# A change to a kernel

A Trainium2 kernel in Tile for eight cores. Each change is traced through the code before it is run; then its result is given, and at the end why.

## The inputs

From the reference program:

~~~python
kernel_name = 'mk_adj_preln_d1_adj_r2_1bc152'
_drawn_inputs = setup_float32
def setup_float32(seed: int=0):
    np.random.seed(seed)
    _w = jnp.asarray
    def _rec_inputs():
        import jax
        import jax.numpy as jnp
        _gk = jax.random.key(0)
        x = -0.0002928 + 1 * jax.random.normal(jax.random.fold_in(_gk, 1), (4096, 256), jnp.float32)
        _w = (1.0 + jnp.arange(4096, dtype=jnp.float32)) ** (-0.5)
        _w = _w / _w.mean()
        _pij = jnp.clip(0.00195312 * _w[:, None] * _w[None, :], 0.0, 1.0)
        _a = jax.random.uniform(jax.random.fold_in(_gk, 2), (4096, 4096)) < _pij
        _a = jnp.logical_or(_a, jnp.swapaxes(_a, -1, -2))
        _a = jnp.logical_or(_a, jnp.eye(4096, dtype=bool))
        _af = _a.astype(jnp.float32)
        _af = _af * jax.random.uniform(jax.random.fold_in(_gk, 3), (4096, 4096), jnp.float32, 0.05, 5.41998)
        adj = _af
        return (x, adj)
    x, adj = _rec_inputs()
    def _L0_gnn_setup():
        import jax, jax.numpy as jnp
        import numpy as np
        N = 4096
        D = 256
        key = jax.random.key(0)
        ks = jax.random.split(key, 6)
        s = 1.0 / np.sqrt(D)
        return {'x': jax.random.normal(ks[0], (N, D), jnp.float32), 'spatial_encoding': jax.random.normal(ks[1], (N, N), jnp.float32), 'edge_encoding': jax.random.normal(ks[2], (N, N), jnp.float32), 'Wq': jax.random.normal(ks[3], (D, D), jnp.float32) * s, 'bq': jnp.zeros((D,), jnp.float32), 'Wk': jax.random.normal(ks[4], (D, D), jnp.float32) * s, 'bk': jnp.zeros((D,), jnp.float32), 'Wv': jax.random.normal(ks[5], (D, D), jnp.float32) * s, 'bv': jnp.zeros((D,), jnp.float32)}
    _L0_gnn_all = _L0_gnn_setup()
    _L0_gnn_in = {k: v for k, v in _L0_gnn_all.items() if k in ('Wq', 'bq', 'Wk', 'bk', 'Wv', 'bv')}
    del _L0_gnn_all
    return {'x': x, 'adj': adj, 'L0_gnn_Wq': _L0_gnn_in['Wq'], 'L0_gnn_bq': _L0_gnn_in['bq'], 'L0_gnn_Wk': _L0_gnn_in['Wk'], 'L0_gnn_bk': _L0_gnn_in['bk'], 'L0_gnn_Wv': _L0_gnn_in['Wv'], 'L0_gnn_bv': _L0_gnn_in['bv']}
def setup_float32(seed=0):
    import zlib
    import numpy as np
    out = dict(_drawn_inputs(seed))
    spreads = {'L0_gnn_bq': (0.0, 0.71), 'L0_gnn_bk': (0.0, 0.8), 'L0_gnn_bv': (0.0, 0.1)}
    factors = {}
    for name, (base, spread) in spreads.items():
        noise = np.random.default_rng([zlib.crc32(name.encode()), seed]).standard_normal(out[name].shape)
        drawn = base * np.exp(spread * noise) if base else spread * noise
        out[name] = jnp.asarray(drawn.astype(out[name].dtype))
    for name, factor in factors.items():
        out[name] = (out[name] * factor).astype(out[name].dtype)
    return out
def setup_inputs():
    return {k: jnp.asarray(v).astype(jnp.bfloat16) for k, v in setup_float32(0).items()}
~~~

## The kernel

This version passes the check below.

~~~python
import concourse.bass as bass
from concourse import mybir
from concourse.masks import make_identity
F32 = mybir.dt.float32
BF16 = mybir.dt.bfloat16
U32 = mybir.dt.uint32
ALU = mybir.AluOpType
ACTF = mybir.ActivationFunctionType
AX = mybir.AxisListType
ENG = mybir.EngineType
GROUPS = [list(range(8))]
def input_shard_spec():
    return {}
def kernel(tc, ins, outs):
    nc = tc.nc
    x, adj = ins["x"], ins["adj"]
    Wq, bq, Wk = ins["L0_gnn_Wq"], ins["L0_gnn_bq"], ins["L0_gnn_Wk"]
    Wv, bv = ins["L0_gnn_Wv"], ins["L0_gnn_bv"]
    out = outs[0]
    pid_sp = nc.sync.partition_id()
    def after(one, other):
        tc.add_manual_dep(
            one.ins, other.ins.name,
            mybir.DependencyInfo(mybir.DependencyClass.Sync, mybir.DependencyReason.DATA), reason="dma order",
        )
    with (
        tc.tile_pool(name="const", bufs=1) as cp,
        tc.tile_pool(name="work", bufs=3) as wp,
        tc.tile_pool(name="psS", bufs=3, space=bass.MemoryType.PSUM) as psS,
        tc.tile_pool(name="psO", bufs=1, space=bass.MemoryType.PSUM) as psO,
        tc.tile_pool(name="psM", bufs=1, space=bass.MemoryType.PSUM) as psM,
        tc.manual_schedule(engines={ENG.PE, ENG.Activation, ENG.DVE, ENG.SP}),
    ):
        def big(name):
            return psS.tile([128, 1024], F32, name=name, tag="s")
        def small(name, shape=(128, 4), dt=F32):
            return psM.tile(list(shape), dt, name=name, tag="m")
        wq_sb = cp.tile([128, 2, 256], BF16, name="wq_sb")
        wk_sb = cp.tile([128, 2, 256], BF16, name="wk_sb")
        nc.scalar.dma_start(out=wq_sb[:], in_=Wq[:, :].rearrange("(h p) d -> p h d", p=128))
        nc.scalar.dma_start(out=wk_sb[:], in_=Wk[:, :].rearrange("(h p) d -> p h d", p=128))
        pid_act = nc.scalar.partition_id()
        xq = cp.tile([128, 2, 2, 256], BF16, name="xq")
        xv = x[:, :].rearrange("(a r b i p) d -> b a i r (p d)", a=4, r=8, b=2, i=32, p=2)
        for b in range(2):
            eng, pid = (nc.sync, pid_sp) if b == 0 else (nc.scalar, pid_act)
            eng.dma_start(
                out=xq[:, b].rearrange("q p d -> q (p d)"),
                in_=xv[b][:, :, bass.ds(pid, 1), :].rearrange("a i r e -> a i (r e)"),
            )
        adj_sb = [cp.tile([128, 4, 1024], BF16, name=f"adj{m}") for m in range(4)]
        av = adj[:, :].rearrange("(m r t j) (a k) -> m t a j r k", m=4, r=8, t=4, j=32, a=4)
        def load_adj(m, t, eng=nc.sync, pid=pid_sp):
            return eng.dma_start(
                out=adj_sb[m][:, t, :],
                in_=av[m, t][:, :, bass.ds(pid, 1), :].rearrange("a j r k -> a j (r k)"),
            )
        wv_sb = cp.tile([128, 2, 256], BF16, name="wv_sb")
        brow = cp.tile([1, 256], BF16, name="brow")
        bvb = cp.tile([128, 256], BF16, name="bvb")
        bvb3 = cp.tile([128, 128], BF16, name="bvb3")
        for t in range(3):
            load_adj(0, t)
        nc.gpsimd.dma_start(out=brow[:], in_=bq[:].rearrange("(o d) -> o d", o=1))
        nc.gpsimd.dma_start(out=wv_sb[:], in_=Wv[:, :].rearrange("(h p) d -> p h d", p=128))
        load_adj(0, 3, nc.gpsimd, nc.gpsimd.partition_id())
        eps = cp.tile([128, 1], F32, name="eps")
        nc.vector.memset(eps[:], 1e-5)
        ones = cp.tile([1, 8], BF16, name="ones")
        nc.vector.memset(ones[:], 1.0)
        junk = cp.tile([128, 2], F32, name="junk")
        nc.scalar.activation(out=junk[:, 0:1], in_=eps[:], func=ACTF.Abs_reciprocal_sqrt)
        zeros = cp.tile([128, 512], BF16, name="zeros")
        nc.vector.memset(zeros[:], 0.0)
        warm = psO.tile([128, 512], F32, name="warm", tag="O")
        def keep_busy(n, cols=512):
            for _ in range(n):
                nc.tensor.matmul(warm[:, 0:cols], lhsT=zeros[:, 0:128], rhs=zeros[:, 0:cols], start=True, stop=True)
        keep_busy(9)
        ident = cp.tile([128, 128], BF16, name="ident")
        make_identity(nc, ident[:])
        m2i = cp.tile([4, 4], BF16, name="m2i")
        nc.gpsimd.tensor_scalar(out=m2i[:], in0=ident[0:4, 0:4], scalar1=-2.0, scalar2=None, op0=ALU.mult)
        V_own = cp.tile([128, 4, 2, 129], BF16, name="V_own")
        nc.gpsimd.memset(V_own[:, :, :, 128:129], 1.0)
        xr = cp.tile([128, 3, 256], BF16, name="xr")
        xr3 = cp.tile([128, 2, 128], BF16, name="xr3")
        hT_own = cp.tile([128, 2, 2, 128, 2], BF16, name="hT_own")
        sts, mvs, rss, hns = [], [], [], []
        for b in range(2):
            sts.append(wp.tile([128, 2, 6], F32, name="st", tag="st", bufs=2))
            mvs.append(wp.tile([128, 2, 2], F32, name="mv", tag="mv", bufs=2))
            rss.append(wp.tile([128, 2], F32, name="rs", tag="rs", bufs=2))
            hns.append(wp.tile([128, 2, 256], BF16, name="hn", tag="hn", bufs=2))
        def ln_stats(b, p):
            nc.vector.bn_stats(out=sts[b][:, p, :], in_=xq[:, b, p, :])
        def ln_std(b):
            for p in range(2):
                nc.vector.bn_aggr(out=mvs[b][:, p, :], in_=sts[b][:, p, :])
            nc.scalar.activation(
                out=rss[b][:], in_=mvs[b][:, :, 1], func=ACTF.Abs_reciprocal_sqrt, bias=eps[:], scale=1.0
            )
        def ln_scale(b):
            for p in range(2):
                nc.vector.tensor_scalar(
                    out=hns[b][:, p, :], in0=xq[:, b, p, :], scalar1=mvs[b][:, p, 0:1], scalar2=rss[b][:, p : p + 1],
                    op0=ALU.subtract, op1=ALU.mult,
                )
        def ln_flip(b, p):
            hps = psS.tile([128, 2, 128], BF16, name="hps", tag="s")
            for dh in range(2):
                nc.tensor.transpose(hps[:, dh, :], hns[b][:, p, 128 * dh : 128 * dh + 128], ident[:])
            return nc.scalar.activation(out=hT_own[:, b, :, :, p], in_=hps[:], func=ACTF.Relu)
        bqc = cp.tile([128, 2], BF16, name="bqc")
        bp = cp.tile([128, 2], F32, name="bp")
        ln_stats(0, 0)
        ln_stats(0, 1)
        ln_std(0)
        ln_scale(0)
        ln_stats(1, 0)
        ln_stats(1, 1)
        ln_flip(0, 0)
        ln_flip(0, 1)
        ln_std(1)
        ln_scale(1)
        A = cp.tile([128, 2, 256], BF16, name="A")
        aps = big("aps")
        for mh in range(2):
            for kh in range(2):
                nc.tensor.matmul(
                    aps[:, 256 * mh : 256 * mh + 256], lhsT=wq_sb[:, kh, 128 * mh : 128 * mh + 128],
                    rhs=wk_sb[:, kh, :], start=(kh == 0), stop=(kh == 1),
                )
        bps = small("bps")
        for h in range(2):
            nc.tensor.matmul(
                bps[:, h : h + 1], lhsT=brow[:, 128 * h : 128 * h + 128], rhs=ones[:, 0:1], start=True, stop=True
            )
        nc.scalar.copy(out=A[:].rearrange("d h e -> d (h e)"), in_=aps[:, 0:512])
        keep_busy(3)
        ln_flip(1, 0)
        last_relu = ln_flip(1, 1)
        wvT = cp.tile([128, 2, 256], BF16, name="wvT")
        wps = psS.tile([128, 2, 256], BF16, name="wps", tag="s")
        for vh in range(2):
            for dh in range(2):
                nc.tensor.transpose(
                    wps[:, dh, 128 * vh : 128 * vh + 128], wv_sb[:, vh, 128 * dh : 128 * dh + 128], ident[:]
                )
        nc.scalar.copy(out=wvT[:], in_=wps[:])
        nc.scalar.activation(out=junk[:, 1:2], in_=rss[1][:, 0:1], func=ACTF.Exp)
        nc.vector.tensor_copy(out=bqc[:], in_=bps[:, 0:2])
        bps2 = small("bps2")
        for eh in range(2):
            for kh in range(2):
                nc.tensor.matmul(
                    bps2[:, eh : eh + 1], lhsT=wk_sb[:, kh, 128 * eh : 128 * eh + 128], rhs=bqc[:, kh : kh + 1],
                    start=(kh == 0), stop=(kh == 1),
                )
        nc.vector.tensor_copy(out=bp[:], in_=bps2[:, 0:2])
        qp = cp.tile([128, 2, 2, 128, 2], BF16, name="qp")
        def q_proj(b):
            qps = big("qps")
            for eh in range(2):
                for dh in range(2):
                    nc.tensor.matmul(
                        qps[:, 256 * eh : 256 * eh + 256], lhsT=A[:, dh, 128 * eh : 128 * eh + 128],
                        rhs=hT_own[:, b, dh].rearrange("d c p -> d (c p)"), start=(dh == 0), stop=(dh == 1),
                    )
            for eh in range(2):
                nc.vector.tensor_scalar(
                    out=qp[:, eh, b].rearrange("e c p -> e (c p)"), in0=qps[:, 256 * eh : 256 * eh + 256],
                    scalar1=bp[:, eh : eh + 1], scalar2=1.0 / 32.0, op0=ALU.add, op1=ALU.mult,
                )
        q_proj(0)
        q_proj(1)
        vps = {}
        def v_mul(b):
            vps[b] = small("vps0", (128, 512)) if b == 0 else psO.tile([128, 512], F32, name="vps1", tag="O")
            for p in range(2):
                for dh in range(2):
                    nc.tensor.matmul(
                        vps[b][:, 256 * p : 256 * p + 256], lhsT=hT_own[:, b, dh, :, p], rhs=wvT[:, dh, :],
                        start=(dh == 0), stop=(dh == 1),
                    )
        def v_out(b):
            return nc.scalar.copy(
                out=V_own[:, 2 * b : 2 * b + 2, :, 0:128], in_=vps[b][:].rearrange("q (p c v) -> q p c v", p=2, c=2)
            )
        v_mul(0)
        v_out(0)
        hT = cp.tile([128, 8, 2, 2, 4, 64], BF16, name="hT")
        V = cp.tile([128, 8, 4, 2, 129], BF16, name="V")
        xb = cp.tile([128, 3, 256], F32, name="xb")
        xb3 = cp.tile([128, 2, 128], F32, name="xb3")
        Stile, mxs, Sbs, Ps, PTs, Os = {}, {}, {}, {}, {}, {}
        mps, mr, nps, nm = {}, {}, {}, {}
        def open_group(m):
            if m not in mxs:
                mxs[m] = wp.tile([128, 3, 4], BF16, name="mx", tag="mx", bufs=4)
        def open_sb(m, t):
            if (m, t) not in Sbs:
                Sbs[m, t] = wp.tile([128, 1024], F32, name="sb", tag="sb", bufs=9)
        def qk_bank(m, t, S, rhs):
            c0 = 32 * m + 16 * (t % 2)
            for dh in range(2):
                for a in range(4):
                    nc.tensor.matmul(
                        S[32 * a : 32 * a + 32, :],
                        lhsT=qp[:, dh, t // 2, c0 : c0 + 16, :].rearrange("e c p -> e (c p)"), rhs=rhs(dh, a),
                        start=(dh == 0), stop=(dh == 1), tile_position=(0, 32 * a),
                    )
        pairs = [[(2, 0), (3, 0)], [(0, 1), (1, 1)], [(2, 1), (3, 1)]]
        banks = {}
        def half_bank(t, b):
            if (t, b) not in banks:
                pair = [p for p in pairs if (t, b) in p]
                if pair:
                    S = big("S2")
                    for i, key in enumerate(pair[0]):
                        banks[key] = S[:, 512 * i : 512 * i + 512]
                elif t == 0:
                    banks[t, b] = psO.tile([128, 512], F32, name="S0", tag="O")[:]
                else:
                    banks[t, b] = small("S1", (128, 512))[:]
            return banks[t, b]
        def qk_half(m, t, b):
            qk_bank(m, t, half_bank(t, b), lambda dh, a: hT[:, :, b, dh, a, :])
        def add_half(m, t, b):
            open_group(m)
            open_sb(m, t)
            return nc.vector.tensor_tensor_reduce(
                out=Sbs[m, t][:].rearrange("q (r b c) -> q r b c", r=8, b=2)[:, :, b, :],
                in0=banks[t, b].rearrange("q (r c) -> q r c", r=8),
                in1=adj_sb[m][:, t, :].rearrange("q (r b c) -> q r b c", r=8, b=2)[:, :, b, :],
                scale=1.0, scalar=-3.0e38, op0=ALU.add, op1=ALU.max, accum_out=mxs[m][:, 1 + b, t : t + 1],
            )
        def join_halves(m, t0, t1):
            return nc.vector.tensor_tensor(
                out=mxs[m][:, 0, t0:t1], in0=mxs[m][:, 1, t0:t1], in1=mxs[m][:, 2, t0:t1], op=ALU.max
            )
        def qk(m, t):
            Stile[m, t] = big("S")
            for h in range(2):
                qk_bank(
                    m, t, Stile[m, t][:, 512 * h : 512 * h + 512], lambda dh, a: hT[:, 4 * h : 4 * h + 4, :, dh, a, :]
                )
        def add(m, t):
            open_group(m)
            open_sb(m, t)
            nc.vector.tensor_tensor_reduce(
                out=Sbs[m, t][:], in0=Stile[m, t][:], in1=adj_sb[m][:, t, :],
                scale=1.0, scalar=-3.0e38, op0=ALU.add, op1=ALU.max, accum_out=mxs[m][:, 0, t : t + 1],
            )
        def mx_flip(m, t0, t1):
            mps[m, t0] = small("mps", (4, 128))
            nc.tensor.matmul(
                mps[m, t0][0 : t1 - t0], lhsT=mxs[m][:, 0, t0:t1], rhs=ident[:], start=True, stop=True,
                tile_position=(0, 0),
            )
        def mx_fold(m, t0, t1):
            n = t1 - t0
            mr[m, t0] = wp.tile([4, 32], BF16, name="mr", tag="mr")
            nc.vector.tensor_reduce(
                out=mr[m, t0][0:n], in_=mps[m, t0][0:n].rearrange("t (a j) -> t j a", a=4), axis=AX.X, op=ALU.max
            )
        def mx_back(m, t0, t1):
            n = t1 - t0
            nps[m, t0] = small("nps")
            for a in range(4):
                nc.tensor.matmul(
                    nps[m, t0][32 * a : 32 * a + 32, 0:n], lhsT=mr[m, t0][0:n], rhs=m2i[0:n, 0:n],
                    start=True, stop=True, tile_position=(0, 32 * a),
                )
        def mx_out(m, t0, t1):
            nm[m] = nm.get(m) or wp.tile([128, 4], F32, name="nm", tag="nm", bufs=4)
            nc.scalar.copy(out=nm[m][:, t0:t1], in_=nps[m, t0][:, 0 : t1 - t0])
        def expo(m, t):
            Ps[m, t] = wp.tile([128, 1024], BF16, name="P", tag="P", bufs=6)
            nc.scalar.activation(
                out=Ps[m, t][:], in_=Sbs[m, t][:], func=ACTF.Exp, bias=nm[m][:, t : t + 1], scale=2.0
            )
        def flip(m, t):
            if m not in PTs:
                PTs[m] = cp.tile([128, 16, 4, 32], U32, name=f"PT{m}")
            nc.vector.transpose(
                out=PTs[m][:, :, t, :], in_=Ps[m, t][:].bitcast(U32).rearrange("q (b i) -> q b i", i=32)
            )
        def values(m, ks):
            PTb = PTs[m][:].bitcast(BF16).rearrange("k b t (j p) -> k b t j p", p=2)
            if m not in Os:
                Os[m] = psO.tile([128, 2, 129], F32, name="O", tag="O")
            for k in ks:
                b, r, p = k // 16, (k // 2) % 8, k % 2
                for t in range(4):
                    nc.tensor.matmul(
                        Os[m][32 * t : 32 * t + 32].rearrange("q c v -> q (c v)"), lhsT=PTb[:, 2 * r + b, t, :, p],
                        rhs=V[:, r, 2 * b + p].rearrange("k c v -> k (c v)"),
                        start=(k == 0), stop=(k == 31), tile_position=(0, 32 * t),
                    )
        def values_half(h, ks):
            PTb = PTs[3][:].bitcast(BF16).rearrange("k b t (j p) -> k b (t j) p", p=2)
            if (3, h) not in Os:
                Os[3, h] = psS.tile([128, 129], F32, name="O3", tag="s")
            for k in ks:
                b, r, p = k // 16, (k // 2) % 8, k % 2
                for c in range(2):
                    nc.tensor.matmul(
                        Os[3, h][64 * c : 64 * c + 64, :], lhsT=PTb[:, 2 * r + b, 64 * h : 64 * h + 64, p],
                        rhs=V[:, r, 2 * b + p, c, :], start=(k == 0), stop=(k == 31), tile_position=(0, 64 * c),
                    )
        every = cp.tile([128, 3, 8, 256], BF16, name="every")
        ob = cp.tile([128, 3, 256], BF16, name="ob")
        ri = cp.tile([128, 5], F32, name="ri")
        every3 = cp.tile([64, 2, 8, 256], BF16, name="every3")
        ob3 = cp.tile([128, 2, 128], BF16, name="ob3")
        def recip(m):
            nc.vector.reciprocal(out=ri[:, m : m + 1], in_=Os[m][:, 0, 128:129])
        def norm(m):
            ot = wp.tile([128, 256], F32, name="ot", tag="ot", bufs=2)
            nc.scalar.activation(
                out=ot[:].rearrange("q (c v) -> q c v", c=2), in_=Os[m][:, :, 0:128], func=ACTF.Copy,
                scale=ri[:, m : m + 1],
            )
            nc.gpsimd.tensor_tensor(out=ob[:, m], in0=ot[:], in1=xb[:, m], op=ALU.add)
        def norm_half(h):
            O = Os[3, h]
            nc.vector.reciprocal(out=ri[:, 3 + h : 4 + h], in_=O[:, 128:129])
            nc.vector.scalar_tensor_tensor(
                out=ob3[:, h, :], in0=O[:, 0:128], scalar=ri[:, 3 + h : 4 + h], in1=xb3[:, h, :],
                op0=ALU.mult, op1=ALU.add,
            )
        with tc.collective(replica_groups=GROUPS, shared_outs=[hT[:], V[:]], sems=4) as cc:
            s = cc.sems
            n, trig = [], []
            for b in range(2):
                n.append(cc.remote_dma_broadcast_einops(
                    hT[:, :, b].rearrange("d r h a c -> d r (h a c)"),
                    hT_own[:, b].rearrange("d h c p -> d (h c p)"),
                    remote_sem=s[b], repeat="R p f -> S p R f",
                ))
                trig.append(cc.last_trigger)
            for k in range(2):
                cc.wait_inc(s[k], n[k], acquire=[hT[:, :, k]])
            for t in range(4):
                load_adj(1, t) if t else after(load_adj(1, t), last_relu)
            v_gate = {}
            qk_half(0, 0, 0)
            qk_half(0, 3, 0)
            add_half(0, 0, 0)
            qk_half(0, 2, 0)
            v_mul(1)
            add_half(0, 3, 0)
            qk_half(0, 1, 0)
            v_gate[0] = add_half(0, 2, 0)
            v_gate[1] = v_out(1)
            for b in range(2):
                n.append(cc.remote_dma_broadcast_einops(
                    V[:, :, 2 * b : 2 * b + 2].rearrange("d r m c v -> d r (m c v)"),
                    V_own[:, 2 * b : 2 * b + 2].rearrange("d m c v -> d (m c v)"),
                    remote_sem=s[2 + b], repeat="R p f -> S p R f",
                ))
                trig.append(cc.last_trigger)
                after(trig[-1], v_gate[b])
            qk_half(0, 1, 1)
            add_half(0, 1, 0)
            qk_half(0, 0, 1)
            qk_half(0, 2, 1)
            add_half(0, 0, 1)
            qk_half(0, 3, 1)
            add_half(0, 1, 1)
            qk(1, 2)
            add_half(0, 2, 1)
            add_half(0, 3, 1)
            qk(1, 0)
            adj_gate = join_halves(0, 0, 4)
            after(load_adj(2, 0), adj_gate)
            for t in range(1, 4):
                load_adj(2, t)
            nc.sync.dma_start(
                out=xr[:],
                in_=x[0:3072, :].rearrange("(m r q) d -> q m r d", m=3, r=8)[:, :, bass.ds(pid_sp, 1), :].rearrange(
                    "q m r d -> q (m r) d"
                ),
            )
            nc.sync.dma_start(out=bvb[:], in_=bv[:].rearrange("(o d) -> o d", o=1).to_broadcast([128, 256]))
            for t in range(4):
                load_adj(3, t)
            for c in range(2):
                nc.sync.dma_start(
                    out=xr3[64 * c : 64 * c + 64],
                    in_=x[3072:4096, :].rearrange("(r h q) (c d) -> c q r h d", r=8, h=2, c=2)[c][
                        :, bass.ds(pid_sp, 1)
                    ].rearrange("q r h d -> q (r h) d"),
                )
            nc.sync.dma_start(
                out=bvb3[:], in_=bv[:].rearrange("(c o d) -> c o d", c=2, o=1).to_broadcast([2, 64, 128])
            )
            for k in range(2, 4):
                cc.wait_inc(s[k], n[k], acquire=[V[:, :, 2 * k - 4 : 2 * k - 2]])
        xb_add = nc.gpsimd.tensor_tensor(
            out=xb[:], in0=xr[:], in1=bvb[:].unsqueeze(1).to_broadcast([128, 3, 256]), op=ALU.add
        )
        after(xb_add, trig[3])
        xb3_add = nc.gpsimd.tensor_tensor(
            out=xb3[:], in0=xr3[:], in1=bvb3[:].unsqueeze(1).to_broadcast([128, 2, 128]), op=ALU.add
        )
        after(xb3_add, trig[3])
        with tc.collective(replica_groups=GROUPS, shared_outs=[every[:], every3[:]], sems=5) as cc:
            def send(m):
                n = cc.remote_dma_broadcast_einops(
                    every[:, m], ob[:, m], remote_sem=cc.sems[m], repeat="R p f -> S p R f"
                )
                cc.wait_inc(cc.sems[m], n, acquire=[every[:, m]])
            def send_half(h):
                n = 0
                for c in range(2):
                    n += cc.remote_dma_broadcast_einops(
                        every3[:, h, :, 128 * c : 128 * c + 128], ob3[64 * c : 64 * c + 64, h, :],
                        remote_sem=cc.sems[3 + h], repeat="R p f -> S p R f",
                    )
                cc.wait_inc(cc.sems[3 + h], n, acquire=[every3[:, h]])
            add(1, 2)
            mx_flip(0, 0, 4)
            qk(1, 1)
            mx_fold(0, 0, 4)
            add(1, 0)
            mx_back(0, 0, 4)
            qk(1, 3)
            mx_out(0, 0, 4)
            expo(0, 2)
            add(1, 1)
            qk(2, 0)
            expo(0, 0)
            add(1, 3)
            expo(0, 3)
            flip(0, 0)
            mx_flip(1, 0, 4)
            qk(2, 3)
            expo(0, 1)
            flip(0, 2)
            flip(0, 3)
            qk(2, 1)
            flip(0, 1)
            mx_fold(1, 0, 4)
            values(0, range(0, 4))
            add(2, 1)
            mx_back(1, 0, 4)
            values(0, range(4, 8))
            mx_out(1, 0, 4)
            expo(1, 1)
            values(0, range(8, 12))
            add(2, 0)
            values(0, range(12, 16))
            expo(1, 2)
            values(0, range(16, 20))
            add(2, 3)
            values(0, range(20, 24))
            expo(1, 0)
            qk(2, 2)
            flip(1, 2)
            flip(1, 1)
            expo(1, 3)
            values(0, range(24, 28))
            add(2, 2)
            values(0, range(28, 32))
            qk(3, 1)
            flip(1, 0)
            mx_flip(2, 0, 4)
            recip(0)
            qk(3, 0)
            flip(1, 3)
            norm(0)
            send(0)
            mx_fold(2, 0, 4)
            mx_back(2, 0, 4)
            values(1, range(0, 4))
            add(3, 0)
            mx_out(2, 0, 4)
            expo(2, 1)
            values(1, range(4, 12))
            add(3, 1)
            expo(2, 2)
            values(1, range(12, 20))
            expo(2, 3)
            flip(2, 2)
            values(1, range(20, 24))
            mx_flip(3, 0, 2)
            flip(2, 1)
            values(1, range(24, 28))
            expo(2, 0)
            values(1, range(28, 32))
            flip(2, 3)
            qk(3, 3)
            mx_fold(3, 0, 2)
            flip(2, 0)
            recip(1)
            mx_back(3, 0, 2)
            qk(3, 2)
            norm(1)
            send(1)
            add(3, 3)
            mx_out(3, 0, 2)
            expo(3, 1)
            values(2, range(0, 4))
            add(3, 2)
            values(2, range(4, 8))
            expo(3, 0)
            values(2, range(8, 12))
            mx_flip(3, 2, 4)
            values(2, range(12, 16))
            mx_fold(3, 2, 4)
            flip(3, 0)
            values(2, range(16, 20))
            flip(3, 1)
            mx_back(3, 2, 4)
            values(2, range(20, 24))
            mx_out(3, 2, 4)
            expo(3, 3)
            values(2, range(24, 32))
            expo(3, 2)
            flip(3, 3)
            values_half(0, range(0, 16))
            flip(3, 2)
            values_half(0, range(16, 32))
            values_half(1, range(0, 8))
            norm_half(0)
            send_half(0)
            values_half(1, range(8, 16))
            recip(2)
            norm(2)
            send(2)
            values_half(1, range(16, 32))
            norm_half(1)
            send_half(1)
            for m in range(3):
                nc.sync.dma_start(
                    out=out[1024 * m : 1024 * m + 1024, :].rearrange("(r q) d -> q r d", r=8), in_=every[:, m]
                )
            for h in range(2):
                nc.sync.dma_start(
                    out=out[3072:4096, :].rearrange("(r h q) d -> h q r d", r=8, h=2)[h], in_=every3[:, h]
                )
~~~

## The check

Each version is built for the chip and then run in the instruction-level simulator with its race detector on. The run must end, and the outputs must be finite and agree with the reference within bounds. A version can fail by a data race, a semaphore race, a deadlock, NaN or inf, wrong values, a read of memory that it has not written, or a refusal by the build. The simulator fills memory that was never written with NaN and refuses most reads of bytes that still belong to an earlier tile. Tile gives a tile its slot at its first write; tiles of one tag take their slots in the order in which the code first writes them, while other ready work may be reordered; a deadlock over slots is found when the kernel is built.

## Change 1, to the kernel above

~~~diff
--- before.py
+++ after.py
@@ -61,8 +61,8 @@
         bvb3 = cp.tile([128, 128], BF16, name="bvb3")
         for t in range(3):
             load_adj(0, t)
+        nc.gpsimd.dma_start(out=wv_sb[:], in_=Wv[:, :].rearrange("(h p) d -> p h d", p=128))
         nc.gpsimd.dma_start(out=brow[:], in_=bq[:].rearrange("(o d) -> o d", o=1))
-        nc.gpsimd.dma_start(out=wv_sb[:], in_=Wv[:, :].rearrange("(h p) d -> p h d", p=128))
         load_adj(0, 3, nc.gpsimd, nc.gpsimd.partition_id())
         eps = cp.tile([128, 1], F32, name="eps")
         nc.vector.memset(eps[:], 1e-5)
@@ -83,8 +83,8 @@
         nc.gpsimd.tensor_scalar(out=m2i[:], in0=ident[0:4, 0:4], scalar1=-2.0, scalar2=None, op0=ALU.mult)
         V_own = cp.tile([128, 4, 2, 129], BF16, name="V_own")
         nc.gpsimd.memset(V_own[:, :, :, 128:129], 1.0)
-        xr = cp.tile([128, 3, 256], BF16, name="xr")
-        xr3 = cp.tile([128, 2, 128], BF16, name="xr3")
+        xr = cp.tile([128, 2, 256], BF16, name="xr")
+        xr3 = cp.tile([128, 4, 128], BF16, name="xr3")
         hT_own = cp.tile([128, 2, 2, 128, 2], BF16, name="hT_own")
         sts, mvs, rss, hns = [], [], [], []
         for b in range(2):
@@ -191,8 +191,8 @@
         v_out(0)
         hT = cp.tile([128, 8, 2, 2, 4, 64], BF16, name="hT")
         V = cp.tile([128, 8, 4, 2, 129], BF16, name="V")
-        xb = cp.tile([128, 3, 256], F32, name="xb")
-        xb3 = cp.tile([128, 2, 128], F32, name="xb3")
+        xb = cp.tile([128, 2, 256], F32, name="xb")
+        xb3 = cp.tile([128, 4, 128], F32, name="xb3")
         Stile, mxs, Sbs, Ps, PTs, Os = {}, {}, {}, {}, {}, {}
         mps, mr, nps, nm = {}, {}, {}, {}
         def open_group(m):
@@ -298,22 +298,23 @@
                         rhs=V[:, r, 2 * b + p].rearrange("k c v -> k (c v)"),
                         start=(k == 0), stop=(k == 31), tile_position=(0, 32 * t),
                     )
-        def values_half(h, ks):
-            PTb = PTs[3][:].bitcast(BF16).rearrange("k b t (j p) -> k b (t j) p", p=2)
-            if (3, h) not in Os:
-                Os[3, h] = psS.tile([128, 129], F32, name="O3", tag="s")
+        def values_half(m, h, ks):
+            PTb = PTs[m][:].bitcast(BF16).rearrange("k b t (j p) -> k b (t j) p", p=2)
+            if (m, h) not in Os:
+                pool, tag = (psO, "O") if (m, h) == (2, 0) else (psS, "s")
+                Os[m, h] = pool.tile([128, 129], F32, name="Oh", tag=tag)
             for k in ks:
                 b, r, p = k // 16, (k // 2) % 8, k % 2
                 for c in range(2):
                     nc.tensor.matmul(
-                        Os[3, h][64 * c : 64 * c + 64, :], lhsT=PTb[:, 2 * r + b, 64 * h : 64 * h + 64, p],
+                        Os[m, h][64 * c : 64 * c + 64, :], lhsT=PTb[:, 2 * r + b, 64 * h : 64 * h + 64, p],
                         rhs=V[:, r, 2 * b + p, c, :], start=(k == 0), stop=(k == 31), tile_position=(0, 64 * c),
                     )
-        every = cp.tile([128, 3, 8, 256], BF16, name="every")
-        ob = cp.tile([128, 3, 256], BF16, name="ob")
-        ri = cp.tile([128, 5], F32, name="ri")
-        every3 = cp.tile([64, 2, 8, 256], BF16, name="every3")
-        ob3 = cp.tile([128, 2, 128], BF16, name="ob3")
+        every = cp.tile([128, 2, 8, 256], BF16, name="every")
+        ob = cp.tile([128, 2, 256], BF16, name="ob")
+        ri = cp.tile([128, 6], F32, name="ri")
+        every3 = cp.tile([64, 4, 8, 256], BF16, name="every3")
+        ob3 = cp.tile([128, 4, 128], BF16, name="ob3")
         def recip(m):
             nc.vector.reciprocal(out=ri[:, m : m + 1], in_=Os[m][:, 0, 128:129])
         def norm(m):
@@ -323,11 +324,11 @@
                 scale=ri[:, m : m + 1],
             )
             nc.gpsimd.tensor_tensor(out=ob[:, m], in0=ot[:], in1=xb[:, m], op=ALU.add)
-        def norm_half(h):
-            O = Os[3, h]
-            nc.vector.reciprocal(out=ri[:, 3 + h : 4 + h], in_=O[:, 128:129])
+        def norm_half(m, h):
+            O, u = Os[m, h], 2 * m + h - 4
+            nc.vector.reciprocal(out=ri[:, 2 + u : 3 + u], in_=O[:, 128:129])
             nc.vector.scalar_tensor_tensor(
-                out=ob3[:, h, :], in0=O[:, 0:128], scalar=ri[:, 3 + h : 4 + h], in1=xb3[:, h, :],
+                out=ob3[:, u, :], in0=O[:, 0:128], scalar=ri[:, 2 + u : 3 + u], in1=xb3[:, u, :],
                 op0=ALU.mult, op1=ALU.add,
             )
         with tc.collective(replica_groups=GROUPS, shared_outs=[hT[:], V[:]], sems=4) as cc:
@@ -345,14 +346,15 @@
             for t in range(4):
                 load_adj(1, t) if t else after(load_adj(1, t), last_relu)
             v_gate = {}
+            qk_half(0, 1, 0)
             qk_half(0, 0, 0)
             qk_half(0, 3, 0)
             add_half(0, 0, 0)
             qk_half(0, 2, 0)
+            add_half(0, 1, 0)
             v_mul(1)
-            add_half(0, 3, 0)
-            qk_half(0, 1, 0)
             v_gate[0] = add_half(0, 2, 0)
+            qk(1, 0)
             v_gate[1] = v_out(1)
             for b in range(2):
                 n.append(cc.remote_dma_broadcast_einops(
@@ -362,182 +364,184 @@
                 ))
                 trig.append(cc.last_trigger)
                 after(trig[-1], v_gate[b])
+            add_half(0, 3, 0)
+            qk_half(0, 2, 1)
+            add(1, 0)
+            qk_half(0, 3, 1)
+            qk(1, 2)
+            add_half(0, 3, 1)
+            add_half(0, 2, 1)
             qk_half(0, 1, 1)
-            add_half(0, 1, 0)
+            add(1, 2)
+            qk(1, 1)
+            qk(1, 3)
             qk_half(0, 0, 1)
-            qk_half(0, 2, 1)
+            add_half(0, 1, 1)
+            add(1, 1)
             add_half(0, 0, 1)
-            qk_half(0, 3, 1)
-            add_half(0, 1, 1)
-            qk(1, 2)
-            add_half(0, 2, 1)
-            add_half(0, 3, 1)
-            qk(1, 0)
             adj_gate = join_halves(0, 0, 4)
             after(load_adj(2, 0), adj_gate)
             for t in range(1, 4):
                 load_adj(2, t)
             nc.sync.dma_start(
                 out=xr[:],
-                in_=x[0:3072, :].rearrange("(m r q) d -> q m r d", m=3, r=8)[:, :, bass.ds(pid_sp, 1), :].rearrange(
+                in_=x[0:2048, :].rearrange("(m r q) d -> q m r d", m=2, r=8)[:, :, bass.ds(pid_sp, 1), :].rearrange(
                     "q m r d -> q (m r) d"
                 ),
             )
             nc.sync.dma_start(out=bvb[:], in_=bv[:].rearrange("(o d) -> o d", o=1).to_broadcast([128, 256]))
             for t in range(4):
                 load_adj(3, t)
-            for c in range(2):
-                nc.sync.dma_start(
-                    out=xr3[64 * c : 64 * c + 64],
-                    in_=x[3072:4096, :].rearrange("(r h q) (c d) -> c q r h d", r=8, h=2, c=2)[c][
-                        :, bass.ds(pid_sp, 1)
-                    ].rearrange("q r h d -> q (r h) d"),
-                )
+            for m in range(2):
+                for c in range(2):
+                    nc.sync.dma_start(
+                        out=xr3[64 * c : 64 * c + 64, 2 * m : 2 * m + 2],
+                        in_=x[2048 + 1024 * m : 3072 + 1024 * m, :].rearrange(
+                            "(r h q) (c d) -> c q r h d", r=8, h=2, c=2
+                        )[c][:, bass.ds(pid_sp, 1)].rearrange("q r h d -> q (r h) d"),
+                    )
             nc.sync.dma_start(
                 out=bvb3[:], in_=bv[:].rearrange("(c o d) -> c o d", c=2, o=1).to_broadcast([2, 64, 128])
             )
             for k in range(2, 4):
                 cc.wait_inc(s[k], n[k], acquire=[V[:, :, 2 * k - 4 : 2 * k - 2]])
         xb_add = nc.gpsimd.tensor_tensor(
-            out=xb[:], in0=xr[:], in1=bvb[:].unsqueeze(1).to_broadcast([128, 3, 256]), op=ALU.add
+            out=xb[:], in0=xr[:], in1=bvb[:].unsqueeze(1).to_broadcast([128, 2, 256]), op=ALU.add
         )
         after(xb_add, trig[3])
         xb3_add = nc.gpsimd.tensor_tensor(
-            out=xb3[:], in0=xr3[:], in1=bvb3[:].unsqueeze(1).to_broadcast([128, 2, 128]), op=ALU.add
+            out=xb3[:], in0=xr3[:], in1=bvb3[:].unsqueeze(1).to_broadcast([128, 4, 128]), op=ALU.add
         )
         after(xb3_add, trig[3])
-        with tc.collective(replica_groups=GROUPS, shared_outs=[every[:], every3[:]], sems=5) as cc:
+        with tc.collective(replica_groups=GROUPS, shared_outs=[every[:], every3[:]], sems=6) as cc:
             def send(m):
                 n = cc.remote_dma_broadcast_einops(
                     every[:, m], ob[:, m], remote_sem=cc.sems[m], repeat="R p f -> S p R f"
                 )
                 cc.wait_inc(cc.sems[m], n, acquire=[every[:, m]])
-            def send_half(h):
-                n = 0
+            def send_half(m, h):
+                n, u = 0, 2 * m + h - 4
                 for c in range(2):
                     n += cc.remote_dma_broadcast_einops(
-                        every3[:, h, :, 128 * c : 128 * c + 128], ob3[64 * c : 64 * c + 64, h, :],
-                        remote_sem=cc.sems[3 + h], repeat="R p f -> S p R f",
-                    )
-                cc.wait_inc(cc.sems[3 + h], n, acquire=[every3[:, h]])
-            add(1, 2)
+                        every3[:, u, :, 128 * c : 128 * c + 128], ob3[64 * c : 64 * c + 64, u, :],
+                        remote_sem=cc.sems[2 + u], repeat="R p f -> S p R f",
+                    )
+                cc.wait_inc(cc.sems[2 + u], n, acquire=[every3[:, u]])
+            qk(2, 2)
+            add(1, 3)
             mx_flip(0, 0, 4)
-            qk(1, 1)
+            mx_flip(1, 0, 4)
+            qk(2, 3)
+            mx_fold(1, 0, 4)
             mx_fold(0, 0, 4)
-            add(1, 0)
+            mx_back(1, 0, 4)
+            qk(3, 0)
+            mx_out(1, 0, 4)
+            add(2, 2)
+            expo(1, 2)
             mx_back(0, 0, 4)
-            qk(1, 3)
+            add(2, 3)
+            expo(1, 0)
+            qk(3, 1)
+            expo(1, 1)
+            add(3, 0)
+            mx_flip(2, 2, 4)
+            qk(3, 3)
+            expo(1, 3)
+            mx_fold(2, 2, 4)
+            add(3, 1)
+            mx_back(2, 2, 4)
+            qk(3, 2)
+            mx_out(2, 2, 4)
+            expo(2, 2)
+            add(3, 3)
+            mx_flip(3, 0, 2)
             mx_out(0, 0, 4)
+            expo(2, 3)
+            mx_fold(3, 0, 2)
+            flip(2, 2)
+            mx_back(3, 0, 2)
+            mx_out(3, 0, 2)
+            flip(2, 3)
+            expo(3, 0)
+            add(3, 2)
+            values_half(2, 1, range(0, 8))
+            expo(3, 1)
+            values_half(2, 1, range(8, 16))
+            mx_flip(3, 2, 4)
+            mx_fold(3, 2, 4)
+            flip(3, 1)
+            mx_back(3, 2, 4)
+            values_half(2, 1, range(16, 24))
+            mx_out(3, 2, 4)
+            flip(3, 0)
+            expo(3, 2)
+            values_half(2, 1, range(24, 32))
+            values_half(3, 0, range(0, 8))
+            norm_half(2, 1)
+            send_half(2, 1)
+            expo(3, 3)
+            values_half(3, 0, range(8, 16))
+            flip(3, 2)
+            values_half(3, 0, range(16, 24))
+            expo(0, 3)
+            flip(3, 3)
+            values_half(3, 0, range(24, 32))
+            values_half(3, 1, range(0, 8))
+            norm_half(3, 0)
+            send_half(3, 0)
+            expo(0, 1)
+            values_half(3, 1, range(8, 16))
+            flip(0, 3)
+            values_half(3, 1, range(16, 24))
             expo(0, 2)
-            add(1, 1)
+            values_half(3, 1, range(24, 32))
+            norm_half(3, 1)
+            send_half(3, 1)
             qk(2, 0)
             expo(0, 0)
-            add(1, 3)
-            expo(0, 3)
+            flip(0, 2)
+            flip(0, 1)
+            qk(2, 1)
             flip(0, 0)
-            mx_flip(1, 0, 4)
-            qk(2, 3)
-            expo(0, 1)
-            flip(0, 2)
-            flip(0, 3)
-            qk(2, 1)
-            flip(0, 1)
-            mx_fold(1, 0, 4)
+            flip(1, 0)
             values(0, range(0, 4))
-            add(2, 1)
-            mx_back(1, 0, 4)
-            values(0, range(4, 8))
-            mx_out(1, 0, 4)
-            expo(1, 1)
-            values(0, range(8, 12))
             add(2, 0)
-            values(0, range(12, 16))
-            expo(1, 2)
-            values(0, range(16, 20))
-            add(2, 3)
-            values(0, range(20, 24))
-            expo(1, 0)
-            qk(2, 2)
+            values(0, range(4, 12))
             flip(1, 2)
+            values(0, range(12, 20))
+            flip(1, 3)
+            values(0, range(20, 32))
+            recip(0)
             flip(1, 1)
-            expo(1, 3)
-            values(0, range(24, 28))
-            add(2, 2)
-            values(0, range(28, 32))
-            qk(3, 1)
-            flip(1, 0)
-            mx_flip(2, 0, 4)
-            recip(0)
-            qk(3, 0)
-            flip(1, 3)
             norm(0)
             send(0)
-            mx_fold(2, 0, 4)
-            mx_back(2, 0, 4)
-            values(1, range(0, 4))
-            add(3, 0)
-            mx_out(2, 0, 4)
+            add(2, 1)
+            values(1, range(0, 20))
+            mx_flip(2, 0, 2)
+            values(1, range(20, 24))
+            mx_fold(2, 0, 2)
+            mx_back(2, 0, 2)
+            values(1, range(24, 28))
+            mx_out(2, 0, 2)
             expo(2, 1)
-            values(1, range(4, 12))
-            add(3, 1)
-            expo(2, 2)
-            values(1, range(12, 20))
-            expo(2, 3)
-            flip(2, 2)
-            values(1, range(20, 24))
-            mx_flip(3, 0, 2)
+            values(1, range(28, 32))
+            expo(2, 0)
             flip(2, 1)
-            values(1, range(24, 28))
-            expo(2, 0)
-            values(1, range(28, 32))
-            flip(2, 3)
-            qk(3, 3)
-            mx_fold(3, 0, 2)
-            flip(2, 0)
             recip(1)
-            mx_back(3, 0, 2)
-            qk(3, 2)
             norm(1)
             send(1)
-            add(3, 3)
-            mx_out(3, 0, 2)
-            expo(3, 1)
-            values(2, range(0, 4))
-            add(3, 2)
-            values(2, range(4, 8))
-            expo(3, 0)
-            values(2, range(8, 12))
-            mx_flip(3, 2, 4)
-            values(2, range(12, 16))
-            mx_fold(3, 2, 4)
-            flip(3, 0)
-            values(2, range(16, 20))
-            flip(3, 1)
-            mx_back(3, 2, 4)
-            values(2, range(20, 24))
-            mx_out(3, 2, 4)
-            expo(3, 3)
-            values(2, range(24, 32))
-            expo(3, 2)
-            flip(3, 3)
-            values_half(0, range(0, 16))
-            flip(3, 2)
-            values_half(0, range(16, 32))
-            values_half(1, range(0, 8))
-            norm_half(0)
-            send_half(0)
-            values_half(1, range(8, 16))
-            recip(2)
-            norm(2)
-            send(2)
-            values_half(1, range(16, 32))
-            norm_half(1)
-            send_half(1)
-            for m in range(3):
+            flip(2, 0)
+            values_half(2, 0, range(0, 32))
+            norm_half(2, 0)
+            send_half(2, 0)
+            for m in range(2):
                 nc.sync.dma_start(
                     out=out[1024 * m : 1024 * m + 1024, :].rearrange("(r q) d -> q r d", r=8), in_=every[:, m]
                 )
-            for h in range(2):
-                nc.sync.dma_start(
-                    out=out[3072:4096, :].rearrange("(r h q) d -> h q r d", r=8, h=2)[h], in_=every3[:, h]
-                )
+            for m in range(2, 4):
+                for h in range(2):
+                    nc.sync.dma_start(
+                        out=out[1024 * m : 1024 * m + 1024, :].rearrange("(r h q) d -> h q r d", r=8, h=2)[h],
+                        in_=every3[:, 2 * m + h - 4],
+                    )
~~~

### Trace

**1. Hunks in order.**
- gpsimd DMAs: `wv_sb` now loads before `brow`.
- `xr`, `xb`: 3→2 groups. `xr3`, `xb3`: 2→4 units.
- `values_half(m, h, ks)`: takes `m`. Tile `Oh` is in `psO` tag "O" for (2,0), otherwise in `psS` tag "s".
- `every` [128,2,8,256], `every3` [64,4,8,256], `ob`, `ob3`, `ri` [128,6].
- `norm_half(m, h)`: unit `u = 2*m + h - 4`, `ri` column 2+u.
- First collective: new order of `qk_half`, `add_half`, `qk`, `add`. The `xr` and `xr3` loads are reshaped.
- Second collective: `sems=6`, `send_half(m, h)` on `cc.sems[2 + u]`, and a wholly new order of `mx_*`, `expo`, `flip`, `values`.
- Output DMAs: two groups of 1024 rows and four halves.

**2. Early DMAs.** `wv_sb` and `brow` are separate tiles, and their readers (`wps` transposes, `bps` matmuls) come later. Tile orders the tracked writes before those reads. Closed.

**3. Unit indices.** (2,0)→0, (2,1)→1, (3,0)→2, (3,1)→3. `ri` columns 2..5 fit 6, and `recip` uses 0 and 1. Semaphores 2..5 fit `sems=6`, with `send` on 0 and 1. `xr3[..., 2 * m : 2 * m + 2]` for m=0,1 loads rows 2048+1024m, halves h=0,1, so units 0..3 match. The output DMA reads `every3[:, 2 * m + h - 4]` for m=2,3, again 0..3. Every unit is sent: (2,1), (3,0), (3,1), (2,0). Closed.

**4. SBUF space.** The xr, xb and ob pairs trade bytes evenly. `every` goes 12288→8192 and `every3` 8192→16384, a growth of 4096. Large items in bytes per partition: adj 32768, PT 32768, sb 36864, P 12288, hT 16384, V 16512, every pair 24576. That is 172160. The remaining tiles (weights 3072, A and wvT 2048, xq, hT_own, qp, V_own about 8.2K, xr pair 2048, xb pair 4096, ob pair 2048, ot 2048, hn 2048, zeros, ident, bias rows and small ones about 4K) bring it near 202000. The Trainium skill gives about 208 KiB usable (SBUF page), 212992 bytes. It fits by more than 5 KiB.

**5. `psS`, tag "s", three slots, first collective.** Order of first writes: pair A (2,0)/(3,0), `qk(1,0)`, pair C (2,1)/(3,1), `qk(1,2)`, pair B (0,1)/(1,1), `qk(1,1)`, `qk(1,3)`.
- `qk(1,2)` needs A. A is freed by `add_half(0, 3, 0)`, whose input `qk_half(0, 3, 0)` is earlier on PE.
- Pair B needs `qk(1,0)`'s slot, freed by `add(1, 0)`, which is issued before `add_half(0, 3, 1)`.
- `qk(1,1)` needs C, freed by `add_half(0, 2, 1)`.
- `qk(1,3)` needs `add(1, 2)`, which does not depend on it.
- `qk(2,2)` needs `add(1, 1)` or `add_half(0, 0, 1)`. Both have inputs earlier on PE.

No cycle here.

**6. `psO` and `psM` in the first collective.** `S1` (t=1, b=0) takes the one `psM` slot after `vps0`, which `v_out(0)` frees. `S0` takes `psO` and `add_half(0, 0, 0)` frees it. `v_mul(1)` then writes `vps1` there. `S1` is freed by `add_half(0, 1, 0)`. Closed.

**7. `psM` at the start of the second collective.** `psM` has `bufs=1`, and `small` gives everything `tag="m"`: one slot for all `mps` and `nps` tiles. The printed order is
`mx_flip(0, 0, 4)`, `mx_flip(1, 0, 4)`, `qk(2, 3)`, `mx_fold(1, 0, 4)`, `mx_fold(0, 0, 4)`, `mx_back(1, 0, 4)`.
- `mx_flip(0)` on PE writes `mps[0,0]` into the slot. Its only reader is `mx_fold(0, 0, 4)`.
- `mx_flip(1)` on PE writes `mps[1,0]`, a second tile of the tag. It needs the slot, so it must wait for `mx_fold(0)`.
- On DVE, `mx_fold(1)` stands before `mx_fold(0)`. It reads `mps[1,0]`, which only `mx_flip(1)` writes.

Question: is this the circle `mx_flip(1)` → `mx_fold(0)` → `mx_fold(1)` → `mx_flip(1)`? DVE is in `tc.manual_schedule(engines={...})`, so the code's order is taken as its order.

**8. Could DVE reordering dissolve it?** Suppose DVE work could be moved. Both folds write a tile of `tag="mr"` (`mr[m, t0] = wp.tile([4, 32], ...)`). Tiles of one tag are first written in code order, so `mr[1,0]` is written before `mr[0,0]`. That again puts `mx_fold(1)` before `mx_fold(0)`. The three `mr` buffers do not help, because the order of first writes is what binds. Likewise `mps[0,0]` must come before `mps[1,0]` by the order of tag "m". The circle stands on either reading.

**9. Old order, for contrast.** It had `mx_flip(0)`, `mx_fold(0)`, `mx_back(0)`, `mx_out(0)`, and only then `mx_flip(1)`. Each tile of tag "m" lost its reader before the next was written. The new order has two consecutive flips with the folds reversed.

**10. Further along tag "m".** `mx_back(0, 0, 4)` writes `nps[0,0]`, read only by `mx_out(0, 0, 4)`. The next tile of the tag is `mps[2,2]` from `mx_flip(2, 2, 4)`, which therefore needs `mx_out(0)`. On ACT, `mx_out(0, 0, 4)` stands after `mx_out(2, 2, 4)`. That reads `nps[2,2]` from `mx_back(2, 2, 4)`, which needs `mx_fold(2, 2, 4)` and so `mx_flip(2, 2, 4)`. This is a second circle of the same kind: `mx_flip(2)` → `mx_out(0)` → `mx_out(2)` → `mx_flip(2)`. `mps[3,0]` from `mx_flip(3, 0, 2)` also precedes `mx_out(0)`.

**11. `sb`, nine slots.** Eight are held by groups 0 and 1, and `add(2, 2)` takes the ninth. `add(2, 3)` needs a free one from `expo(1, 2)`, which stands before it but needs `mx_out(1)`. Without the first circle this would proceed, as would `add(3, 0)` after `expo(1, 0)`, `add(3, 1)` after `expo(1, 1)`, and `add(3, 3)` after `expo(1, 3)`.

**12. `P`, six slots.** Four are held by group 1 until its late flips, plus (2,2) and (2,3). `expo(3, 0)` needs `flip(2, 2)`, and `expo(3, 1)` needs `flip(2, 3)`. Each later `expo` has a flip already due: `expo(3, 2)` after `flip(3, 1)`, `expo(3, 3)` after `flip(3, 0)`, `expo(0, 0)` after `flip(0, 2)`. No circle.

**13. `Oh` tiles.** (2,1), (3,0), (3,1) take "s" slots freed by group 3's adds. (2,0) takes `psO` after `norm(1)`. Each is closed by its own `norm_half`. `start=(k == 0)` writes all 128 partitions at k=0 through the two column tiles. Closed.

**14. Weighing.** Indices, space, semaphores and the other tags close. Tag "m" does not: with one slot, `mx_flip(1)` waits for `mx_fold(0)`, which is ordered behind the fold that needs `mx_flip(1)`. This holds on every schedule that keeps either DVE's code order or the `mr` order. The second circle through `mx_out(0)` would follow. A deadlock over slots is found when the kernel is built, so the forecast is a deadlock, ahead of any value being computed.

Verdict before the run: it deadlocks (chance of passing: 3 in 100).

### Result

The version deadlocked.

~~~text
concourse.bass_interp.DeadlockException: Deadlock detected!
Tile mps_485 (needed by I-486, InstMatmult from kernel.py::257) is waiting for a slot of tag 'm' of pool 'psM' (bufs=1); all of that tag's slots are held by mps_483.
If the tiles on a line above must be live at the same time, raise bufs= for their tag or give some of them another tag.
Core 0, ins I-488, InstMatmult from kernel.py::208 deadlocked waiting for instruction I-486, InstMatmult from kernel.py::257 to start in instruction I-488
Core 0, ins I-489, InstMatmult from kernel.py::208 deadlocked waiting for instruction I-488, InstMatmult from kernel.py::208 to start in instruction I-489
Core 0, ins I-490, InstMatmult from kernel.py::208 deadlocked waiting for instruction I-488, InstMatmult from kernel.py::208 to start in instruction I-490
Core 0, ins I-492, InstMatmult from kernel.py::208 deadlocked waiting for instruction I-491, InstMatmult from kernels/tile_own_2
~~~

## Trying a fix

Step 7 found it: mps_485 is `mx_flip(1, 0, 4)`'s tile, written by I-486, and mps_483 is `mx_flip(0, 0, 4)`'s. Step 10's second circle must go too. PSUM's eight banks are all taken, so raising `bufs` is out: each group must flip, fold, back and out in turn.

~~~diff
--- before.py
+++ after.py
@@ -430,9 +430,7 @@
             qk(2, 2)
             add(1, 3)
-            mx_flip(0, 0, 4)
             mx_flip(1, 0, 4)
             qk(2, 3)
             mx_fold(1, 0, 4)
-            mx_fold(0, 0, 4)
             mx_back(1, 0, 4)
             qk(3, 0)
@@ -440,7 +438,10 @@
             add(2, 2)
             expo(1, 2)
+            mx_flip(0, 0, 4)
+            mx_fold(0, 0, 4)
             mx_back(0, 0, 4)
             add(2, 3)
             expo(1, 0)
+            mx_out(0, 0, 4)
             qk(3, 1)
             expo(1, 1)
@@ -457,5 +458,4 @@
             add(3, 3)
             mx_flip(3, 0, 2)
-            mx_out(0, 0, 4)
             expo(2, 3)
             mx_fold(3, 0, 2)
~~~

Group 1 now finishes with tag "m" before group 0 begins, and `mx_out(0, 0, 4)` precedes `mx_flip(2, 2, 4)`, so both circles open. No tile or byte is added; `sb` still peaks at nine. The remaining risk is `P`: `expo(0, 0)` waits for `flip(0, 2)`, printed after it, but on another engine and independent of it. A fault hidden so far in the new send order is the other doubt. Chance of passing: 83 in 100.

The patched version passed the check.

The run confirms that the build ends and the values agree; the patched version was not run on a chip. It cures the fault and keeps group 1 ahead of group 0, giving up the overlap of their chains. "each group must flip, fold, back and out in turn" is too strong: `mx_fold(1, 0, 4)` frees the slot, so group 0's flip and fold could precede `mx_back(1, 0, 4)`. The move of `mx_out(0, 0, 4)` was not tested alone.

## Why change 1 failed

The deciding rule lies in the code: with `bufs=1`, a tile of tag "m" must lose its last reader before the next is written, and `tc.manual_schedule` keeps each listed engine in printed order. A fold that frees the slot therefore cannot stand behind one that reads the next tile. Before the change, `mx_fold(0, 0, 4)` stood ahead of `mx_fold(1, 0, 4)` on DVE, which kept this circle from forming.

On a chip. The build stops while the instructions are being ordered, so no program exists and nothing reaches a chip.

The trace in hindsight. The forecast was right. Step 7 decided it, with the correct circle; step 8 rests on the stated first-write order and supports it.

Step 12 is false in "Each later `expo` has a flip already due … `expo(0, 0)` after `flip(0, 2)`". The code prints `expo(0, 0)` before `flip(0, 2)`. With group 1 holding four of six slots and (0,1), (0,2) the other two, it must wait for a later-printed flip. Its "No circle" still holds, since `flip(0, 2)` reads only what `expo(0, 2)` writes, nothing printed ahead of it on DVE needs `expo(0, 0)`, and the patched version passed with that order unchanged.

Step 11 overreaches in "Without the first circle this would proceed" as applied to `add(3, 1)` and `add(3, 3)`. On DVE both stand behind `mx_fold(2, 2, 4)`, which step 10's second circle would hold.

That second circle, `mx_flip(2, 2, 4)` against `mx_out(0, 0, 4)`, is sound by the code but was not run alone: the part of the message that is printed names only the first blockage. The patched version lacks it, because `mx_out(0, 0, 4)` now precedes `mx_flip(2, 2, 4)`.

To carry over. When a reorder moves writers or readers of a tag with a single slot, list that tag's tiles in order of first write and check that no tile's last reader or writer has to wait, on its own engine or through another, for anything that needs the next tile. With more slots it is enough, for a next tile written in straight code as here, that one of the held tiles can be released.
